# A change to a kernel

A Trainium2 kernel in raw Bass. Each change is traced through the code before it is run; then its result is given, and at the end why.

## The inputs

The reference program's inputs, by name, type and shape:

~~~text
x: float32 [256, 512]
src: int32 [8192]
dst: int32 [8192]
edge_attr_512: float32 [8192, 512]
node_vec1: float32 [256, 1]
L0_gnn_gcn_W: float32 [7, 512, 512]
L0_gnn_gcn_b: float32 [7, 512]
L0_gnn_norm_g: float32 [7, 512]
L0_gnn_norm_b: float32 [7, 512]
L0_gnn_vn_emb: float32 [512]
L0_gnn_vn_W1: float32 [6, 512, 512]
L0_gnn_vn_b1: float32 [6, 512]
L0_gnn_vn_g: float32 [6, 512]
L0_gnn_vn_beta: float32 [6, 512]
L0_gnn_vn_W2: float32 [6, 512, 512]
L0_gnn_vn_b2: float32 [6, 512]
L1_gnn_f_w1: float32 [64, 16]
L1_gnn_f_b1: float32 [16]
L1_gnn_f_w2: float32 [16, 16]
L1_gnn_f_b2: float32 [16]
L1_gnn_s1_w: float32 [4, 16, 512]
L1_gnn_s1_b: float32 [4, 512]
L1_gnn_b1_w: float32 [4, 16, 512]
L1_gnn_b1_b: float32 [4, 512]
L1_gnn_wq: float32 [4, 512, 512]
L1_gnn_bq: float32 [4, 512]
L1_gnn_wk: float32 [4, 512, 512]
L1_gnn_bk: float32 [4, 512]
L1_gnn_wv: float32 [4, 512, 512]
L1_gnn_bv: float32 [4, 512]
L1_gnn_wo: float32 [4, 512, 512]
L1_gnn_bo: float32 [4, 512]
L1_gnn_s2_w: float32 [4, 16, 512]
L1_gnn_s2_b: float32 [4, 512]
L1_gnn_b2_w: float32 [4, 16, 512]
L1_gnn_b2_b: float32 [4, 512]
L1_gnn_m_w1: float32 [4, 512, 512]
L1_gnn_m_b1: float32 [4, 512]
L1_gnn_m_w2: float32 [4, 512, 512]
L1_gnn_m_b2: float32 [4, 512]
L2_gnn_wc: float32 [512, 512]
L2_gnn_wn: float32 [512, 512]
L2_gnn_bias: float32 [512]
L3_gnn_path_coeffs: float32 [64]
L3_gnn_path_indices: int32 [64, 3]
~~~

## The kernel

This version passes the check below. Parts that the changes do not touch are left out, as marked.

~~~python
from contextlib import ExitStack
import concourse.bass as bass
import concourse.mybir as mybir
import numpy as np
F32 = mybir.dt.float32
BF16 = mybir.dt.bfloat16
I32 = mybir.dt.int32
ALU = mybir.AluOpType
ACT = mybir.ActivationFunctionType
AX = mybir.AxisListType
P = 128
N = 256
NT = N // P
D = 512
CT = D // P
E = 8192
ET = E // P
LAYERS = 7
BLOCKS = 4
HEADS = 4
DH = D // HEADS
NF = 32
NC = 16
SEGS, EXT, PATHS = 16, 32, 64
GROUPS = 5
TG = -(-ET // GROUPS)
SIZES = [min(TG, ET - g * TG) for g in range(GROUPS)]
RING = 4
EDGE_AT = [0, 3, 0, 3, 0]
SOURCE_AT = [1, 4, 2, 1, 4]
SUM_AT = [2, 1, 4, 2, 1]
SRC_CUT = 4
HOT = 4
LN_EPS = 1e-5
MSG_EPS = 1e-7
AHEAD = 2
CONSTS = 17
MASKED = -1e30
TINY = 1e-30
DEN_SCALE = float(2.0 ** 40)
DEN_SHIFT = float(40 * np.log(2.0))
DEN_TINY = float(2.0 ** -60)
TWO_PI = 2 * np.pi
PI_A = 6.28125
PI_B = float(np.floor((TWO_PI - PI_A) * 2 ** 24) / 2 ** 24)
PI_C = float(TWO_PI - PI_A - PI_B)
ROUND = 12582912.0
PI_CLIP = 3.1415925
COL_A = [("norm_g", LAYERS), ("norm_b", LAYERS), ("vn_emb", 1), ("vn_g", LAYERS - 1), ("vn_beta", LAYERS - 1)]
COL_B = [("vn_b2", LAYERS - 1), ("bq", BLOCKS), ("bk", BLOCKS), ("m_b1", BLOCKS)]
def column_table():
    at, col = {}, 0
    for name, n in COL_A + COL_B:
        at[name] = col
        col += CT * n
    return at, CT * sum(n for _, n in COL_A), CT * sum(n for _, n in COL_B)
LN_L0_LAST, LN_L1_IN, LN_BLOCK, LN_L2, LN_L3 = 7, 8, 9, 17, 18
OUT_L2, OUT_L3 = LN_L1_IN + 1, LN_L1_IN + 2
TR_BLOCK, TR_L2 = 7, 15
class Steps:
    def __init__(self, eng, sem):
        self.eng, self.sem, self.base, self.n = eng, sem, 0, 0
    def link(self, ins):
        self.n += 1
        ins.then_inc(self.sem, 1)
        self.eng.wait_ge(self.sem, self.base + self.n)
    def enter(self, it, per):
        self.outer, self.start, self.per = self.base, self.base + self.n, per
        self.base, self.n = it * per + self.start, 0
    def leave(self, times):
        assert self.n == self.per, self.n
        self.base, self.n = self.start, self.per * times
def gnn_stack_kernel(nc, A, out):
    COL, NCOL_A, NCOL_B = column_table()
    ctx = ExitStack()
    with ctx:
        def sb(name, shape, dt=F32):
            return ctx.enter_context(nc.sbuf_tensor(name, shape, dt))
        def sem(name):
            return ctx.enter_context(nc.semaphore(name))
        PS = ctx.enter_context(nc.psum_tensor("PS", [P, 8, 512], F32))
        def chunks(bank):
            return PS[:, bank:bank + 2, :].rearrange("p b (c n) -> p (b c) n", n=N)
        GW = TG * D
# ... lines 85 to 87 left out
        W = big[:, GW:GW + 6 * CT * D]
        wbuf = [W[:, i * CT * D:(i + 1) * CT * D].rearrange("p (c n) -> p c n", c=CT) for i in range(6)]
        R = big[:, 3 * GW:3 * GW + 10 * 1024]
        spare = big[:, 3 * GW + 10 * 1024:5 * GW]
        def region(k, n=1):
            return R[:, 1024 * k:1024 * (k + n)]
        def as_c(ap):
            return ap.rearrange("p (c n) -> p c n", c=CT)
        def as_t(ap):
            return ap.rearrange("p (t n) -> p t n", t=NT)
# ... lines 98 to 117 left out
        CUT = E // SRC_CUT
# ... lines 119 to 122 left out
        brow = tail[:, 0:4 * D]
# ... lines 124 to 144 left out
        ident = sb("ident", [P, P])
        ones = sb("ones", [P, P])
# ... lines 147 to 150 left out
        zero, ln_tiny, den_shift, one, ln_eps = (consts[:, i:i + 1] for i in range(5))
# ... lines 152 to 157 left out
        nwt = sb("nwt", [P, NT])
        rstd = sb("rstd", [P, NT])
        hsum = sb("hsum", [P, CT])
        vn = sb("vn", [P, CT])
        vtmp = sb("vtmp", [P, CT])
        vhid = sb("vhid", [P, CT])
        vrow = spare[0:1, N:N + D]
        vst = sb("vst", [1, 6])
        vmv = sb("vmv", [1, 2])
        vvar = sb("vvar", [1, 4])
        hmax = sb("hmax", [P, CT])
        vne = sb("vne", [P, CT])
        mmax = sb("mmax", [P, CT])
        smax = sb("smax", [P, NT * HEADS])
        nmax = sb("nmax", [P, NT * HEADS])
        den = sb("den", [P, NT * HEADS])
# ... lines 174 to 190 left out
        w_in = [sem(f"w_in{i}") for i in range(6)]
# ... lines 192 to 194 left out
        zeroed, consts_set, edges_f, hot_ready, hot_used, cnt_done, cnt_set, cntT_done, cntT_set = map(
            sem, ["zeroed", "consts_set", "edges_f", "hot_ready", "hot_used", "cnt_done", "cnt_set", "cntT_done",
                  "cntT_set"])
        par_turned, cols_set, srcT_set = map(sem, ["par_turned", "cols_set", "srcT_set"])
        angle_set, emb_set, cond_a, cond_z, cond_e, cond_s, cond_b, cond_set = map(
            sem, ["angle_set", "emb_set", "cond_a", "cond_z", "cond_e", "cond_s", "cond_b", "cond_set"])
        ln_var, ln_est, ln_out, tr_done = map(sem, ["ln_var", "ln_est", "ln_out", "tr_done"])
        bias_added = sem("bias_added")
        dve_step, act_step = sem("dve_step"), sem("act_step")
        hT_ready, vn_in, vn_hid, vn_var, vn_est, vn_row, vn_col, vn_act, vn_out = map(
            sem, ["hT_ready", "vn_in", "vn_hid", "vn_var", "vn_est", "vn_row", "vn_col", "vn_act", "vn_out"])
        m_ready, md_ready, mT_done, mdT_done, ex_ready, mex_ready, den_done, num_done, rec_est, z_ready, conv_done = map(
            sem, ["m_ready", "md_ready", "mT_done", "mdT_done", "ex_ready", "mex_ready", "den_done", "num_done",
                  "rec_est", "z_ready", "conv_done"])
        tab_done, tab_ready, y_ready, yT_ready, q_done, k_done, v_done, q_ready, k_ready, v_ready = map(
            sem, ["tab_done", "tab_ready", "y_ready", "yT_ready", "q_done", "k_done", "v_done", "q_ready", "k_ready",
                  "v_ready"])
# ... lines 212 to 218 left out
                  "tile_summed", "final"])
        block = ctx.enter_context(nc.Block())
        def halves(bank):
            return PS[:, bank, :].rearrange("p (t d) -> p t d", t=NT)
        def bias_of(i):
            k = min(i, 3)
            return brow[0:1 if i == 1 else P, k * D:(k + 1) * D]
        def rows(ap):
            return ap.rearrange("(c p) n -> p c n", p=P)
        def one_row(ap):
            return ap.rearrange("(a n) -> a n", a=1)
        def nodes(ap):
            return ap.rearrange("(t p) d -> p t d", p=P)
        @block.sync
        def _(sp):
            def load_w(i, weight, bias):
                sp.dma_start(wbuf[i], rows(weight)).then_inc(w_in[i], 16)
                if bias is not None:
                    sp.dma_start(bias_of(i), one_row(bias) if i == 1 else spread(one_row(bias))).then_inc(w_in[i], 16)
            def spread(row):
                return row.to_broadcast([P, D])
            def load_tab(i, k, b):
                ws, bs, wb, bb = [("s1_w", "s1_b", "b1_w", "b1_b"), ("s2_w", "s2_b", "b2_w", "b2_b")][i]
                sp.dma_start(tabw[0:NC, i, 0, :], A["L1_gnn_" + ws][b, :, :]).then_inc(tabw_in[i], 16)
                sp.dma_start(tabw[0:NC, i, 1, :], A["L1_gnn_" + wb][b, :, :]).then_inc(tabw_in[i], 16)
                sp.dma_start(tabw[NC:NC + 1, i, 0, :], A["L1_gnn_" + bs][bass.ds(b, 1), :]).then_inc(tabw_in[i], 16)
                sp.dma_start(tabw[NC:NC + 1, i, 1, :], A["L1_gnn_" + bb][bass.ds(b, 1), :]).then_inc(tabw_in[i], 16)
            sp.dma_start(src_i[:], A["src"].rearrange("(p t) -> p t", t=ET)).then_inc(edges_in, 16)
            sp.dma_start(dst_i[:], A["dst"].rearrange("(p t) -> p t", t=ET)).then_inc(edges_in, 16)
            sp.dma_start(emb, A["node_vec1"].rearrange("n a -> a n").to_broadcast([2 * NF, N])).then_inc(noise_in, 16)
            sp.dma_start(fw1[:], A["L1_gnn_f_w1"]).then_inc(noise_in, 16)
            sp.dma_start(fw2[:], A["L1_gnn_f_w2"]).then_inc(noise_in, 16)
# ... lines 251 to 258 left out
                    a = a.rearrange("(c p) -> c p", p=P) if n == 1 else a.rearrange("l (c p) -> (l c) p", p=P)
                    sp.dma_start(tile[r:r + CT * n, :], a).then_inc(par_in, 16)
                    r += CT * n
            sp.dma_start(path_raw[:], A["L3_gnn_path_indices"].rearrange("(a k) c -> a (k c)", a=1)).then_inc(path_in, 16)
            sp.dma_start(coef[:], one_row(A["L3_gnn_path_coeffs"]).to_broadcast([P, PATHS])).then_inc(path_in, 16)
            load_w(0, A["L0_gnn_gcn_W"][0], A["L0_gnn_gcn_b"][0])
            load_w(1, A["L0_gnn_vn_W1"][0], A["L0_gnn_vn_b1"][0])
            load_w(2, A["L0_gnn_vn_W2"][0], None)
            def load_src(c):
                sp.dma_start(src_all[:, (c % 3) * CUT:(c % 3 + 1) * CUT],
                             one_row(A["src"])[:, c * CUT:(c + 1) * CUT].to_broadcast([P, CUT])).then_inc(src_in[c], 16)
            for c in range(3):
                load_src(c)
            for k, name in enumerate(("norm_g", "norm_b")):
                sp.dma_start(gb[:, k, :], A["L0_gnn_" + name][LAYERS - 1:LAYERS, :].to_broadcast([P, D])).then_inc(gb_in, 16)
            load_w(3, A["L1_gnn_wq"][0], None)
            load_w(4, A["L1_gnn_wk"][0], None)
            load_w(5, A["L1_gnn_wv"][0], A["L1_gnn_bv"][0])
            load_tab(0, 0, 0)
            load_tab(1, 0, 0)
            sp.wait_ge(srcT_set, NT)
            load_src(3)
            def edge_group(g):
                rows_of = A["edge_attr_512"].rearrange("(p t) d -> p t d", t=ET)
                sp.dma_start(part[EDGE_AT[g]][:, 0:SIZES[g], :], rows_of[:, g * TG:g * TG + SIZES[g], :]).then_inc(x2_in[g], 16)
            def conv_weights(l):
                sp.wait_ge(conv_done, l * 2)
                sp.wait_ge(bias_added, l)
                sp.dma_start(wbuf[0], rows(A["L0_gnn_gcn_W"][bass.ds(l, 1)].rearrange("a k n -> (a k) n"))).then_inc(w_in[0], 16)
                sp.dma_start(bias_of(0), spread(A["L0_gnn_gcn_b"][bass.ds(l, 1), :])).then_inc(w_in[0], 16)
            with sp.Fori(1, LAYERS - 1) as l:
                conv_weights(l)
                sp.wait_ge(vn_hid, l)
                sp.dma_start(wbuf[1], rows(A["L0_gnn_vn_W1"][bass.ds(l, 1)].rearrange("a k n -> (a k) n"))).then_inc(w_in[1], 16)
                sp.dma_start(bias_of(1), A["L0_gnn_vn_b1"][bass.ds(l, 1), :]).then_inc(w_in[1], 16)
                sp.wait_ge(vn_out, l)
                sp.dma_start(wbuf[2], rows(A["L0_gnn_vn_W2"][bass.ds(l, 1)].rearrange("a k n -> (a k) n"))).then_inc(w_in[2], 16)
            conv_weights(LAYERS - 1)
            sp.wait_ge(srcT_set, SRC_CUT * NT)
            edge_group(0)
            sp.wait_ge(vn_hid, LAYERS - 1)
            load_w(1, A["L1_gnn_m_w1"][0], None)
            sp.wait_ge(vn_out, LAYERS - 1)
            load_w(2, A["L1_gnn_m_w2"][0], A["L1_gnn_m_b2"][0])
            sp.wait_ge(conv_done, 2 * LAYERS)
            sp.wait_ge(bias_added, LAYERS)
            load_w(0, A["L1_gnn_wo"][0], A["L1_gnn_bo"][0])
            def w_at(name, b):
                return rows(A["L1_gnn_" + name][bass.ds(b, 1)].rearrange("a k n -> (a k) n"))
            with sp.Fori(0, BLOCKS - 1) as b:
                sp.wait_ge(tab_done, b * 8 + 4)
                load_tab(0, 0, b + 1)
                sp.wait_ge(q_done, b * 2 + 2)
                sp.dma_start(wbuf[3], w_at("wq", b + 1)).then_inc(w_in[3], 16)
                sp.wait_ge(k_done, b * 2 + 2)
                sp.dma_start(wbuf[4], w_at("wk", b + 1)).then_inc(w_in[4], 16)
                sp.wait_ge(v_done, b * 2 + 2)
                sp.dma_start(wbuf[5], w_at("wv", b + 1)).then_inc(w_in[5], 16)
                sp.wait_ge(v_ready, b * 2 + 2)
                sp.dma_start(bias_of(5), spread(A["L1_gnn_bv"][bass.ds(b + 1, 1), :])).then_inc(w_in[5], 16)
                sp.wait_ge(tab_done, b * 8 + 8)
                load_tab(1, 0, b + 1)
                sp.wait_ge(proj_done, b * 2 + 2)
                sp.dma_start(wbuf[0], w_at("wo", b + 1)).then_inc(w_in[0], 16)
                sp.wait_ge(bias_added, b * 2 + (LAYERS + 1))
                sp.dma_start(bias_of(0), spread(A["L1_gnn_bo"][bass.ds(b + 1, 1), :])).then_inc(w_in[0], 16)
                sp.wait_ge(up_done, b * 2 + 2)
                sp.dma_start(wbuf[1], w_at("m_w1", b + 1)).then_inc(w_in[1], 16)
                sp.wait_ge(down_done, b * 2 + 2)
                sp.dma_start(wbuf[2], w_at("m_w2", b + 1)).then_inc(w_in[2], 16)
                sp.wait_ge(bias_added, b * 2 + (LAYERS + 2))
                sp.dma_start(bias_of(2), spread(A["L1_gnn_m_b2"][bass.ds(b + 1, 1), :])).then_inc(w_in[2], 16)
            sp.wait_ge(q_done, 2 * BLOCKS)
            load_w(3, A["L2_gnn_wn"], None)
            sp.wait_ge(v_done, 2 * BLOCKS)
            sp.wait_ge(v_ready, 2 * BLOCKS)
            load_w(5, A["L2_gnn_wc"], A["L2_gnn_bias"])
            sp.wait_ge(hs_ready, 1)
# ... lines 337 to 386 left out
        def _(act):
            steps = Steps(act, act_step)
            def rsqrt_estimate(n):
                act.wait_ge(ln_var, n + 1)
                steps.link(act.activation(lnv[:], mv[:, :, 1], ACT.Ln, bias=ln_eps))
                act.activation(est[:], lnv[:], ACT.Exp, bias=zero, scale=-0.5).then_inc(ln_est, 1)
            def turned(tr):
                for b in range(2):
                    act.wait_ge(tr_done, tr * 2 + (b + 1))
                    yield b
            act.wait_ge(consts_set, CONSTS)
            act.wait_ge(angle_set, 1)
            act.activation(emb, turns, ACT.Sin, bias=zero[0:2 * NF, :]).then_inc(emb_set, 1)
            act.preload_act_table_set("natural_log_exp_and_others")
            act.wait_ge(cond_z, 1)
            act.activation(ce, cz, ACT.Exp, bias=zero[0:NC, :], scale=-1.0).then_inc(cond_e, 1)
            def layer0(l, first):
                rsqrt_estimate(l)
                for b in turned(l):
                    for c in (2 * b, 2 * b + 1):
                        if first:
                            act.activation(hT[:, c, :], chunks(0)[:, c, :], ACT.Relu, bias=zero).then_inc(hT_ready, 1)
                        else:
                            act.activation(hT[:, c, :], chunks(0)[:, c, :], ACT.Relu,
                                           bias=cols[:, bass.ds(l * CT + (COL["norm_b"] - CT + c), 1)],
                                           scale=cols[:, bass.ds(l * CT + (COL["norm_g"] - CT + c), 1)],
                                           accum_out=hsum[:, c:c + 1]).then_inc(hT_ready, 1)
                if not first:
                    act.wait_ge(vn_var, l)
                    steps.link(act.activation(vvar[0:1, 1:2], vmv[0:1, 1:2], ACT.Ln, bias=ln_eps[0:1, :]))
                    act.activation(vvar[0:1, 2:3], vvar[0:1, 1:2], ACT.Exp, bias=zero[0:1, :], scale=-0.5).then_inc(vn_est, 1)
                for b in range(2):
                    act.wait_ge(mdT_done, l * 2 + (b + 1))
                    act.activation(ex[:, :, b * N:(b + 1) * N], halves(6 + b), ACT.Exp, bias=zero).then_inc(ex_ready, 1)
                for b in range(2):
                    act.wait_ge(den_done, l * 2 + (b + 1))
                    steps.link(act.activation(rec[:, 2 * b:2 * b + 2, :], chunks(0)[:, 2 * b:2 * b + 2, :], ACT.Ln,
                                              bias=ln_tiny, scale=DEN_SCALE))
                    act.activation(rec[:, 2 * b:2 * b + 2, :], rec[:, 2 * b:2 * b + 2, :], ACT.Exp, bias=den_shift,
                                   scale=-1.0).then_inc(rec_est, 1)
            act.wait_ge(cols_set, 2)
            layer0(0, True)
            act.wait_ge(cond_b, 1)
            act.activation(condT[0:NC, :], PS[0:NC, 7, 0:N], ACT.Identity, bias=fb[:, 1:2]).then_inc(cond_set, 1)
            with act.Fori(1, LAYERS) as l:
                steps.enter(l - 1, 4)
# ... lines 433 to 436 left out
            def table(k, part):
                for t in range(NT):
                    act.wait_ge(tab_done, k * 4 + (2 * part + t + 1))
                    act.activation(tab[:, part, t, :], PS[:, 4 + 2 * part + t, :], ACT.Identity,
                                   bias=zero if part else one).then_inc(tab_ready, 1)
            def y_turned(k):
                for b in turned(k + TR_BLOCK):
                    act.activation(hT[:, 2 * b:2 * b + 2, :], chunks(0)[:, 2 * b:2 * b + 2, :], ACT.Copy).then_inc(yT_ready, 1)
            with act.Fori(0, BLOCKS) as b:
                steps.enter(b, 2)
# ... lines 447 to 483 left out
            def x1_tile(g, j, u):
                act.wait_ge(x1_done, j + (g * TG + 1))
                act.activation(part[SOURCE_AT[g]][:, bass.ds(j, 1), :].rearrange("p a d -> p (a d)"),
                               PS[:, 2 + u, :], ACT.Copy).then_inc(x1_ready, 1)
            def x1_group(g):
                with act.Fori(0, SIZES[g] // RING) as q:
                    for u in range(RING):
                        x1_tile(g, q * RING + u, (g * TG + u) % RING)
                for j in range(SIZES[g] // RING * RING, SIZES[g]):
                    x1_tile(g, j, (g * TG + j) % RING)
            def hot(tile, u, count):
                act.activation(hotd[:, u, :], iota_f[:], ACT.Square, bias=dst_n[:, bass.ds(tile, 1)]).then_inc(hot_squared, 1)
                act.wait_ge(hot_squared, count)
                act.activation(hotd[:, u, :], hotd[:, u, :], ACT.Relu, bias=one, scale=-1.0).then_inc(hotd_ready, 1)
# ... lines 498 to 514 left out
        def _(pe):
            def mm(o, lhsT, rhs, start, stop):
                return pe.matmul(o, lhsT, rhs, start=start, stop=stop)
# ... lines 518 to 534 left out
            pe.wait_ge(emb_set, 1)
            mm(PS[0:NC, 6, 0:N], fw1[:], emb, True, True).then_inc(cond_a, 1)
            def turn(tr, ready, value):
                for t in range(NT):
                    pe.wait_ge(ready, value + (t + 1))
                    for c in range(CT):
                        ins = pe.transpose(chunks(0)[:, c, t * P:(t + 1) * P], xn[:, t, c * P:(c + 1) * P], ident[:])
                        if t == NT - 1 and c % 2:
                            ins.then_inc(tr_done, 1)
            def dense(bank, inT, i, done, ready, value):
                for t in range(NT):
                    for c in range(CT):
                        if t == 0 and c % 2 == 0 and ready is not None:
                            pe.wait_ge(ready, value + (c // 2 + 1))
                        ins = mm(PS[:, bank + t, :], inT[:, c, t * P:(t + 1) * P], wbuf[i][:, c, :], c == 0, c == CT - 1)
                    ins.then_inc(done, 1)
            def dense_T(bank, i, inT, done, ready, value):
                for o in range(CT):
                    for c in range(CT):
                        if o == 0 and c % 2 == 0 and ready is not None:
                            pe.wait_ge(ready, value + (c // 2 + 1))
                        ins = mm(chunks(bank)[:, o, :], wbuf[i][:, c, o * P:(o + 1) * P], inT[:, c, :], c == 0, c == CT - 1)
                    if o % 2:
                        ins.then_inc(done, 1)
            def layer0(l, first):
                if not first:
                    pe.wait_ge(w_in[1], l * 32)
                turn(l, ln_out, l * 2)
                if not first:
                    mm(PS[0:1, 2, :], ones[0:1, 0:1], bias_of(1), True, False)
                    pe.wait_ge(vn_in, l)
                    for c in range(CT):
                        ins = mm(PS[0:1, 2, :], vtmp[:, c:c + 1], wbuf[1][:, c, :], False, c == CT - 1)
                    ins.then_inc(vn_hid, 1)
                    pe.wait_ge(vn_row, l)
                    for c in range(CT):
                        ins = mm(PS[:, 3, c:c + 1], vrow[0:1, c * P:(c + 1) * P], ones[0:1, 0:1], True, True)
                    ins.then_inc(vn_col, 1)
                    pe.wait_ge(w_in[2], l * 16)
                    pe.wait_ge(vn_act, l)
                    for o in range(CT):
                        for c in range(CT):
                            ins = mm(PS[:, 3, CT + o:CT + o + 1], wbuf[2][:, c, o * P:(o + 1) * P], vhid[:, c:c + 1],
                                     c == 0, c == CT - 1)
                    ins.then_inc(vn_out, 1)
                for b in range(2):
                    for val, bank, ready, done in ((m, 4, m_ready, mT_done), (md, 6, md_ready, mdT_done)):
                        pe.wait_ge(ready, l * 2 + (b + 1))
                        for c in range(2):
                            for t in range(NT):
                                ins = pe.transpose(halves(bank + b)[:, t, c * P:(c + 1) * P],
                                                   val[:, 2 * b + c, t * P:(t + 1) * P], ident[:])
                        ins.then_inc(done, 1)
                for val, bank, ready, done in ((ex, 0, ex_ready, den_done), (mex, 2, mex_ready, num_done)):
                    for c in range(CT):
                        if c % 2 == 0:
                            pe.wait_ge(ready, l * 2 + (c // 2 + 1))
                        for t in range(NT):
                            ins = mm(chunks(bank)[:, c, :], val[:, t, c * P:(c + 1) * P], cnt[:, t, :], t == 0, t == NT - 1)
                        if c % 2:
                            ins.then_inc(done, 1)
                pe.wait_ge(w_in[0], l * 32 + 32)
                for b in range(2):
                    pe.wait_ge(z_ready, l * 2 + (b + 1))
                    for t in range(NT):
                        for c in (2 * b, 2 * b + 1):
                            ins = mm(PS[:, 4 + t, :], z[:, c, t * P:(t + 1) * P], wbuf[0][:, c, :], c == 0, c == CT - 1)
                        if b:
                            ins.then_inc(conv_done, 1)
            pe.wait_ge(cols_set, 4)
            layer0(0, True)
            pe.wait_ge(cond_s, 1)
            mm(PS[0:NC, 7, 0:N], fw2[:], cz, True, True).then_inc(cond_b, 1)
            with pe.Fori(1, LAYERS) as l:
                layer0(l, False)
            def table(k, i, b):
                pe.wait_ge(tabw_in[i], b * 64 + 64)
                for j in range(4):
                    t = j % 2
                    mm(PS[:, 4 + j, :], condT[:, t * P:(t + 1) * P], tabw[:, i, j // 2, :], True, True).then_inc(tab_done, 1)
            pe.wait_ge(cond_set, 1)
            pe.wait_ge(ln_out, LN_L1_IN * 2 + 2)
            with pe.Fori(0, BLOCKS) as b:
                table(b * 2, 0, b)
                turn(b * 2 + TR_BLOCK, y_ready, b * 4)
                pe.wait_ge(w_in[3], b * 16 + 16)
                dense_T(2, 3, hT, q_done, yT_ready, b * 4)
# ... lines 622 to 644 left out
                for hd in range(HEADS):
# ... lines 646 to 651 left out
                    if hd % 2:
                        ins.then_inc(o_done, 1)
                pe.wait_ge(w_in[0], b * 32 + (LAYERS + 1) * 32)
                dense(2, oT, 0, proj_done, o_ready, b * 2)
                table(b * 2 + 1, 1, b)
                turn(b * 2 + (TR_BLOCK + 1), y_ready, b * 4 + 2)
                pe.wait_ge(w_in[1], b * 16 + ((LAYERS - 1) * 32 + 16))
                dense_T(2, 1, hT, up_done, yT_ready, b * 4 + 2)
                pe.wait_ge(w_in[2], b * 32 + ((LAYERS - 1) * 16 + 32))
                pe.wait_ge(up_ready, b * 4 + 4)
                dense(0, mT, 2, down_done, None, 0)
            turn(TR_L2, ln_out, OUT_L2 * 2)
            pe.wait_ge(w_in[3], 16 * (BLOCKS + 1))
            dense(2, hT, 3, beta_done, yT_ready, 4 * BLOCKS)
            pe.wait_ge(w_in[5], 32 * (BLOCKS + 1))
            dense(4, hT, 5, alpha_done, None, 0)
            pe.wait_ge(beta_ready, 2)
            for s in range(NT):
                for t in range(NT):
                    ins = mm(PS[:, 6 + s, :], cntT[:, t, s * P:(s + 1) * P], v[:, t, :], t == 0, t == NT - 1)
                ins.then_inc(gamma_done, 1)
            def gather(g, j, u, first):
                tile = j + g * TG
                if not first:
                    pe.wait_ge(x1_ready, j + (g * TG + 1 - RING))
                for s in range(NT):
                    for k in range(3):
                        ins = mm(PS[:, 2 + u, :], srcT[:, s, bass.ds(tile * P, P)], hs[:, k, s, :],
                                 s == 0 and k == 0, s == NT - 1 and k == 2)
                ins.then_inc(x1_done, 1)
            def gather_group(g):
                start = 0
                if g == 0:
                    for j in range(RING):
                        gather(g, j, j, True)
                    start = 1
                with pe.Fori(start, SIZES[g] // RING) as q:
                    for u in range(RING):
                        gather(g, q * RING + u, (g * TG + u) % RING, False)
                for j in range(SIZES[g] // RING * RING, SIZES[g]):
                    gather(g, j, (g * TG + j) % RING, False)
            def add_tile(g, j, u):
                pe.wait_ge(hotd_ready, j + (g * TG + 1))
                for t in range(NT):
                    ins = pe.matmul(PS[:, t, :], hotd[:, u, t * P:(t + 1) * P],
                                    part[SUM_AT[g]][:, bass.ds(j, 1), :].rearrange("p a d -> p (a d)"),
                                    start=False, stop=True, skip_group_check=True)
                ins.then_inc(tile_summed, 1)
            def sum_group(g):
                pe.wait_ge(path_step, (g + 1) * 2 * PATHS)
                with pe.Fori(0, SIZES[g] // RING) as q:
                    for u in range(RING):
                        add_tile(g, q * RING + u, (g * TG + u) % RING)
                for j in range(SIZES[g] // RING * RING, SIZES[g]):
                    add_tile(g, j, (g * TG + j) % RING)
# ... lines 707 to 715 left out
        def _(dve):
# ... lines 717 to 719 left out
            def carry():
                carried.append(0)
                dve.memset(idle[0:1, len(carried):len(carried) + 1], 0.0)
            def newton(y, a, w, o):
                link(dve.tensor_tensor(a, y, y, ALU.mult))
                link(dve.tensor_tensor(a, a, w, ALU.mult))
                link(dve.tensor_scalar(a, a, -0.5, 1.5, ALU.mult, ALU.add))
                link(dve.tensor_tensor(o, y, a, ALU.mult))
            def stats(t, inp):
                return dve.bn_stats(st[:, t, :], inp[:, t, :])
            def variance(n):
                carry()
                for t in range(NT):
                    ins = dve.bn_aggr(mv[:, t, :], st[:, t, :])
                ins.then_inc(ln_var, 1)
                dve.wait_ge(ln_var, n + 1)
                dve.tensor_scalar(var[:], mv[:, :, 1], LN_EPS, None, ALU.add)
            def refine(n):
                dve.wait_ge(ln_est, n + 1)
                newton(est[:], nwt[:], var[:], rstd[:])
            def take_stats(inp):
                for t in range(NT):
                    ins = stats(t, inp)
                link(ins)
            def layer_norm(n, inp):
                variance(n)
                refine(n)
                for t in range(NT):
                    dve.tensor_scalar(xn[:, t, :], inp[:, t, :], mv[:, t, 0:1], rstd[:, t:t + 1],
                                      ALU.subtract, ALU.mult).then_inc(ln_out, 1)
            def residual(bank, done, value):
                for t in range(NT):
                    dve.wait_ge(done, value + (t + 1))
                    link(dve.tensor_tensor(h[:, t, :], PS[:, bank + t, :], h[:, t, :], ALU.add))
                    ins = stats(t, h)
                link(ins)
            def add_bias(i, to):
                for t in range(NT):
                    ins = dve.tensor_tensor(to[:, t, :], to[:, t, :], bias_of(i), ALU.add)
                ins.then_inc(bias_added, 1)
# ... lines 760 to 773 left out
            dve.tensor_copy(dst_f[:], dst_i[:]).then_inc(edges_f, 1)
            dve.tensor_scalar(dst_n[:], dst_i[:], -1.0, None, ALU.mult).then_inc(edges_f, 1)
            dve.memset(PS[:, 2:4, :], 0.0).then_inc(edges_f, 1)
            dve.wait_ge(edges_f, 4)
            def hot(tile, k):
                dve.tensor_scalar(hot_s[:, k, :], iota_b[:], src_f[:, bass.ds(tile, 1)], None, ALU.is_equal).then_inc(hot_ready, 1)
                dve.tensor_scalar(hot_d[:, k, :], iota_b[:], dst_f[:, bass.ds(tile, 1)], None, ALU.is_equal).then_inc(hot_ready, 1)
            for k in range(HOT):
                hot(k, k)
# ... lines 783 to 800 left out
            dve.wait_ge(path_in, 32)
            dve.wait_ge(path_clear, 1)
            table = path[0:1, :].rearrange("a (r k) -> a r k", k=4)
            raw = path_raw[0:1, :].rearrange("a (r k) -> a r k", k=3)
            dve.tensor_scalar(table[:, 0:PATHS, 0:2], raw[:, :, 0:2], EXT, None, ALU.mult)
            link(dve.tensor_scalar(table[:, AHEAD:, 2:3], raw[:, :, 2:3], EXT, None, ALU.mult))
            dve.wait_ge(cond_a, 1)
            dve.tensor_scalar(cz, PS[0:NC, 6, 0:N], fb[:, 0:1], None, ALU.add).then_inc(cond_z, 1)
            def layer0(l, first):
                layer_norm(l, x if first else h)
                dve.wait_ge(hT_ready, l * CT + CT)
                if first:
                    link(dve.tensor_copy(vn[:], cols[:, COL["vn_emb"]:COL["vn_emb"] + CT]))
                    dve.tensor_reduce(hmax[:], hT[:], AX.X, ALU.max)
                else:
                    def par(name):
                        return cols[:, bass.ds(l * CT + (COL[name] - CT), CT)]
                    dve.tensor_tensor(vtmp[:], hsum[:], vn[:], ALU.add).then_inc(vn_in, 1)
                    link(dve.tensor_reduce(hmax[:], hT[:], AX.X, ALU.max))
                    dve.wait_ge(w_in[0], l * 32 + 32)
                    carry()
                    add_bias(0, h)
                    dve.wait_ge(vn_hid, l)
                    link(dve.bn_stats(vst[:], PS[0:1, 2, :]))
                    carry()
                    dve.bn_aggr(vmv[:], vst[:]).then_inc(vn_var, 1)
                    dve.wait_ge(vn_var, l)
                    dve.tensor_scalar(vvar[0:1, 0:1], vmv[0:1, 1:2], LN_EPS, None, ALU.add)
                    dve.wait_ge(vn_est, l)
                    newton(vvar[0:1, 2:3], vvar[0:1, 3:4], vvar[0:1, 0:1], vvar[0:1, 1:2])
                    dve.tensor_scalar(vrow[:], PS[0:1, 2, :], vmv[0:1, 0:1], vvar[0:1, 1:2],
                                      ALU.subtract, ALU.mult).then_inc(vn_row, 1)
                    dve.wait_ge(vn_col, l)
                    link(dve.tensor_tensor(vhid[:], PS[:, 3, 0:CT], par("vn_g"), ALU.mult))
                    link(dve.tensor_tensor(vhid[:], vhid[:], par("vn_beta"), ALU.add))
                    dve.tensor_scalar(vhid[:], vhid[:], 0.0, None, ALU.max).then_inc(vn_act, 1)
                    dve.wait_ge(vn_out, l)
                    link(dve.tensor_tensor(vn[:], PS[:, 3, CT:2 * CT], par("vn_b2"), ALU.add))
                link(dve.tensor_scalar(vne[:], vn[:], MSG_EPS, None, ALU.add))
                dve.tensor_tensor(mmax[:], hmax[:], vne[:], ALU.add)
                for b in range(2):
                    for c in (2 * b, 2 * b + 1):
                        ins = dve.tensor_scalar(m[:, c, :], hT[:, c, :], vne[:, c:c + 1], MSG_EPS, ALU.add, ALU.max)
                    ins.then_inc(m_ready, 1)
                    dve.wait_ge(m_ready, l * 2 + (b + 1))
                    if b == 0:
                        link(dve.tensor_scalar(mmax[:], mmax[:], MSG_EPS, None, ALU.max))
# ... lines 848 to 852 left out
                for b in range(2):
                    half = slice(b * N, (b + 1) * N)
                    dve.wait_ge(mT_done, l * 2 + (b + 1))
                    dve.wait_ge(ex_ready, l * 2 + (b + 1))
                    dve.tensor_tensor(mex[:, :, half], halves(4 + b), ex[:, :, half], ALU.mult).then_inc(mex_ready, 1)
                for b in range(2):
                    two = slice(2 * b, 2 * b + 2)
# ... lines 860 to 864 left out
                    link(dve.tensor_tensor(z[:, two, :], chunks(2)[:, two, :], z[:, two, :], ALU.mult))
                    dve.tensor_tensor(z[:, two, :], hv[:, two, :], z[:, two, :], ALU.subtract).then_inc(z_ready, 1)
                if first:
                    dve.wait_ge(cond_e, 1)
                    dve.wait_ge(cond_z, 1)
                    link(dve.tensor_scalar(ce, ce, 1.0, None, ALU.add))
                    link(dve.reciprocal(ce, ce))
                    dve.tensor_tensor(cz, cz, ce, ALU.mult).then_inc(cond_s, 1)
                    dve.wait_ge(w_in[0], 32)
                    for t in range(NT):
                        dve.wait_ge(conv_done, t + 1)
                        ins = dve.tensor_tensor(h[:, t, :], PS[:, 4 + t, :], bias_of(0), ALU.add)
                    ins.then_inc(bias_added, 1)
                    dve.wait_ge(bias_added, 1)
                    take_stats(h)
                else:
                    residual(4, conv_done, l * 2)
            dve.wait_ge(x_in, 16)
            take_stats(x)
            layer0(0, True)
            with dve.Fori(1, LAYERS) as l:
                steps.enter(l - 1, 24)
                layer0(l, False)
            steps.leave(LAYERS - 1)
            layer_norm(LN_L0_LAST, h)
            dve.wait_ge(ln_out, LN_L0_LAST * 2 + 2)
            dve.wait_ge(gb_in, 32)
            for k, op in ((0, ALU.mult), (1, ALU.add)):
# ... lines 893 to 901 left out
            def cond_norm(k):
                variance(k + LN_BLOCK)
                for t in range(NT):
                    dve.wait_ge(tab_ready, k * 4 + (t + 1))
                    ins = dve.scalar_tensor_tensor(out=xn[:, t, :], in0=h[:, t, :], scalar=mv[:, t, 0:1],
                                                   in1=tab[:, 0, t, :], op0=ALU.subtract, op1=ALU.mult)
                link(ins)
                refine(k + LN_BLOCK)
                for t in range(NT):
                    dve.wait_ge(tab_ready, k * 4 + (t + 3))
                    dve.scalar_tensor_tensor(out=xn[:, t, :], in0=xn[:, t, :], scalar=rstd[:, t:t + 1],
                                             in1=tab[:, 1, t, :], op0=ALU.mult, op1=ALU.add).then_inc(y_ready, 1)
            with dve.Fori(0, BLOCKS) as b:
                steps.enter(b, 24)
                cond_norm(b * 2)
                dve.wait_ge(w_in[0], b * 32 + (LAYERS + 1) * 32)
                carry()
                add_bias(0, h)
                for hd in range(HEADS):
                    dve.wait_ge(k_done, b * 2 + (hd // 2 + 1))
                    dve.tensor_scalar(kT[:, hd, :], chunks(4)[:, hd, :], cols[:, bass.ds(b * CT + (COL["bk"] + hd), 1)],
                                      None, ALU.add).then_inc(k_ready, 1)
# ... lines 924 to 1023 left out
_OUTS = [((N, D), "float32")]
def kernel(**inputs):
# ... lines 1026 to 1031 left out
    for name in inputs:
        a = _np.ascontiguousarray(inputs[name])
        arrays[f"in_{name}_dram"] = a
        args[name] = nc.dram_tensor(f"in_{name}_dram", a.shape, _mybir.dt.from_np(a.dtype), kind="ExternalInput").ap()
    shape, dtype = _OUTS[0]
    out = nc.dram_tensor("out_0_dram", shape, _mybir.dt.from_np(_np.dtype(dtype)), kind="ExternalOutput").ap()
# ... lines 1038 to 1041 left out
~~~

## The check

Each version is built for the chip and then run in the instruction-level simulator with its race detector on. The run must end, and the outputs must be finite and agree with the reference within bounds. A version can fail by a data race, a semaphore race, a deadlock, NaN or inf, wrong values, a read of memory that it has not written, or a refusal by the build. The simulator fills memory that was never written with NaN and refuses most reads of bytes that still belong to an earlier tile.

## Change 1, to the kernel above

~~~diff
--- before.py
+++ after.py
@@ -47,7 +47,7 @@
 ROUND = 12582912.0
 PI_CLIP = 3.1415925
 COL_A = [("norm_g", LAYERS), ("norm_b", LAYERS), ("vn_emb", 1), ("vn_g", LAYERS - 1), ("vn_beta", LAYERS - 1)]
-COL_B = [("vn_b2", LAYERS - 1), ("bq", BLOCKS), ("bk", BLOCKS), ("m_b1", BLOCKS)]
+COL_B = [("vn_b1", LAYERS - 1), ("vn_b2", LAYERS - 1), ("bq", BLOCKS), ("bk", BLOCKS), ("m_b1", BLOCKS)]
 def column_table():
     at, col = {}, 0
     for name, n in COL_A + COL_B:
@@ -55,6 +55,7 @@
         col += CT * n
     return at, CT * sum(n for _, n in COL_A), CT * sum(n for _, n in COL_B)
 LN_L0_LAST, LN_L1_IN, LN_BLOCK, LN_L2, LN_L3 = 7, 8, 9, 17, 18
+W1_BANKS, W2_BANKS = (2, 3, 6, 7), (4, 5, 6, 7)
 OUT_L2, OUT_L3 = LN_L1_IN + 1, LN_L1_IN + 2
 TR_BLOCK, TR_L2 = 7, 15
 class Steps:
@@ -161,10 +162,12 @@
         vn = sb("vn", [P, CT])
         vtmp = sb("vtmp", [P, CT])
         vhid = sb("vhid", [P, CT])
-        vrow = spare[0:1, N:N + D]
-        vst = sb("vst", [1, 6])
-        vmv = sb("vmv", [1, 2])
-        vvar = sb("vvar", [1, 4])
+        vcen = sb("vcen", [P, CT])
+        vsq = sb("vsq", [P, CT])
+        vsum = sb("vsum", [P, 2])
+        vvar = sb("vvar", [P, 4])
+        scrap = region(1, 2).rearrange("p (o d) -> p o d", o=CT)
+        w1T, w2T = wbuf[3], wbuf[4]
         hmax = sb("hmax", [P, CT])
         vne = sb("vne", [P, CT])
         mmax = sb("mmax", [P, CT])
@@ -201,8 +204,10 @@
         ln_var, ln_est, ln_out, tr_done = map(sem, ["ln_var", "ln_est", "ln_out", "tr_done"])
         bias_added = sem("bias_added")
         dve_step, act_step = sem("dve_step"), sem("act_step")
-        hT_ready, vn_in, vn_hid, vn_var, vn_est, vn_row, vn_col, vn_act, vn_out = map(
-            sem, ["hT_ready", "vn_in", "vn_hid", "vn_var", "vn_est", "vn_row", "vn_col", "vn_act", "vn_out"])
+        w1_turned, w1T_set, w2_turned, w2T_set = map(sem, ["w1_turned", "w1T_set", "w2_turned", "w2T_set"])
+        hT_ready, vn_in, vn_spread, vn_sum, vn_mean, vn_squares, vn_var, vn_est, vn_act, vn_act_spread = map(
+            sem, ["hT_ready", "vn_in", "vn_spread", "vn_sum", "vn_mean", "vn_squares", "vn_var", "vn_est", "vn_act",
+                  "vn_act_spread"])
         m_ready, md_ready, mT_done, mdT_done, ex_ready, mex_ready, den_done, num_done, rec_est, z_ready, conv_done = map(
             sem, ["m_ready", "md_ready", "mT_done", "mdT_done", "ex_ready", "mex_ready", "den_done", "num_done",
                   "rec_est", "z_ready", "conv_done"])
@@ -222,7 +227,7 @@
             return PS[:, bank, :].rearrange("p (t d) -> p t d", t=NT)
         def bias_of(i):
             k = min(i, 3)
-            return brow[0:1 if i == 1 else P, k * D:(k + 1) * D]
+            return brow[:, k * D:(k + 1) * D]
         def rows(ap):
             return ap.rearrange("(c p) n -> p c n", p=P)
         def one_row(ap):
@@ -234,7 +239,7 @@
             def load_w(i, weight, bias):
                 sp.dma_start(wbuf[i], rows(weight)).then_inc(w_in[i], 16)
                 if bias is not None:
-                    sp.dma_start(bias_of(i), one_row(bias) if i == 1 else spread(one_row(bias))).then_inc(w_in[i], 16)
+                    sp.dma_start(bias_of(i), spread(one_row(bias))).then_inc(w_in[i], 16)
             def spread(row):
                 return row.to_broadcast([P, D])
             def load_tab(i, k, b):
@@ -262,7 +267,7 @@
             sp.dma_start(path_raw[:], A["L3_gnn_path_indices"].rearrange("(a k) c -> a (k c)", a=1)).then_inc(path_in, 16)
             sp.dma_start(coef[:], one_row(A["L3_gnn_path_coeffs"]).to_broadcast([P, PATHS])).then_inc(path_in, 16)
             load_w(0, A["L0_gnn_gcn_W"][0], A["L0_gnn_gcn_b"][0])
-            load_w(1, A["L0_gnn_vn_W1"][0], A["L0_gnn_vn_b1"][0])
+            load_w(1, A["L0_gnn_vn_W1"][0], None)
             load_w(2, A["L0_gnn_vn_W2"][0], None)
             def load_src(c):
                 sp.dma_start(src_all[:, (c % 3) * CUT:(c % 3 + 1) * CUT],
@@ -271,8 +276,6 @@
                 load_src(c)
             for k, name in enumerate(("norm_g", "norm_b")):
                 sp.dma_start(gb[:, k, :], A["L0_gnn_" + name][LAYERS - 1:LAYERS, :].to_broadcast([P, D])).then_inc(gb_in, 16)
-            load_w(3, A["L1_gnn_wq"][0], None)
-            load_w(4, A["L1_gnn_wk"][0], None)
             load_w(5, A["L1_gnn_wv"][0], A["L1_gnn_bv"][0])
             load_tab(0, 0, 0)
             load_tab(1, 0, 0)
@@ -288,18 +291,21 @@
                 sp.dma_start(bias_of(0), spread(A["L0_gnn_gcn_b"][bass.ds(l, 1), :])).then_inc(w_in[0], 16)
             with sp.Fori(1, LAYERS - 1) as l:
                 conv_weights(l)
-                sp.wait_ge(vn_hid, l)
+                sp.wait_ge(w1_turned, l * CT)
                 sp.dma_start(wbuf[1], rows(A["L0_gnn_vn_W1"][bass.ds(l, 1)].rearrange("a k n -> (a k) n"))).then_inc(w_in[1], 16)
-                sp.dma_start(bias_of(1), A["L0_gnn_vn_b1"][bass.ds(l, 1), :]).then_inc(w_in[1], 16)
-                sp.wait_ge(vn_out, l)
+                sp.wait_ge(w2_turned, l * CT)
                 sp.dma_start(wbuf[2], rows(A["L0_gnn_vn_W2"][bass.ds(l, 1)].rearrange("a k n -> (a k) n"))).then_inc(w_in[2], 16)
             conv_weights(LAYERS - 1)
             sp.wait_ge(srcT_set, SRC_CUT * NT)
             edge_group(0)
-            sp.wait_ge(vn_hid, LAYERS - 1)
+            sp.wait_ge(w1_turned, (LAYERS - 1) * CT)
             load_w(1, A["L1_gnn_m_w1"][0], None)
-            sp.wait_ge(vn_out, LAYERS - 1)
+            sp.wait_ge(w2_turned, (LAYERS - 1) * CT)
             load_w(2, A["L1_gnn_m_w2"][0], A["L1_gnn_m_b2"][0])
+            sp.wait_ge(vn_sum, LAYERS - 1)
+            load_w(3, A["L1_gnn_wq"][0], None)
+            sp.wait_ge(m_ready, 2 * LAYERS)
+            load_w(4, A["L1_gnn_wk"][0], None)
             sp.wait_ge(conv_done, 2 * LAYERS)
             sp.wait_ge(bias_added, LAYERS)
             load_w(0, A["L1_gnn_wo"][0], A["L1_gnn_bo"][0])
@@ -400,8 +406,16 @@
             act.preload_act_table_set("natural_log_exp_and_others")
             act.wait_ge(cond_z, 1)
             act.activation(ce, cz, ACT.Exp, bias=zero[0:NC, :], scale=-1.0).then_inc(cond_e, 1)
+            def turned_weights(l, wT, banks, turned_w, wT_set, outs):
+                for o in outs:
+                    act.wait_ge(turned_w, l * CT + (o + 1 - CT))
+                    act.activation(wT[:, o, :], PS[:, banks[o], :], ACT.Copy).then_inc(wT_set, 1)
             def layer0(l, first):
+                if not first:
+                    turned_weights(l, w1T, W1_BANKS, w1_turned, w1T_set, (0, 1))
                 rsqrt_estimate(l)
+                if not first:
+                    turned_weights(l, w1T, W1_BANKS, w1_turned, w1T_set, (2, 3))
                 for b in turned(l):
                     for c in (2 * b, 2 * b + 1):
                         if first:
@@ -412,9 +426,10 @@
                                            scale=cols[:, bass.ds(l * CT + (COL["norm_g"] - CT + c), 1)],
                                            accum_out=hsum[:, c:c + 1]).then_inc(hT_ready, 1)
                 if not first:
+                    turned_weights(l, w2T, W2_BANKS, w2_turned, w2T_set, range(CT))
                     act.wait_ge(vn_var, l)
-                    steps.link(act.activation(vvar[0:1, 1:2], vmv[0:1, 1:2], ACT.Ln, bias=ln_eps[0:1, :]))
-                    act.activation(vvar[0:1, 2:3], vvar[0:1, 1:2], ACT.Exp, bias=zero[0:1, :], scale=-0.5).then_inc(vn_est, 1)
+                    steps.link(act.activation(vvar[:, 1:2], PS[:, 1, 0:1], ACT.Ln, bias=ln_eps, scale=1.0 / D))
+                    act.activation(vvar[:, 2:3], vvar[:, 1:2], ACT.Exp, bias=zero, scale=-0.5).then_inc(vn_est, 1)
                 for b in range(2):
                     act.wait_ge(mdT_done, l * 2 + (b + 1))
                     act.activation(ex[:, :, b * N:(b + 1) * N], halves(6 + b), ACT.Exp, bias=zero).then_inc(ex_ready, 1)
@@ -557,26 +572,31 @@
                     if o % 2:
                         ins.then_inc(done, 1)
             def layer0(l, first):
+                def turn_weights(i, banks, done):
+                    for o in range(CT):
+                        for c in range(CT):
+                            ins = pe.transpose(PS[:, banks[o], c * P:(c + 1) * P], wbuf[i][:, c, o * P:(o + 1) * P], ident[:])
+                        ins.then_inc(done, 1)
+                def spread_column(bank, col, done):
+                    for c in range(CT):
+                        ins = mm(PS[:, bank, c * P:(c + 1) * P], col[:, c:c + 1].to_broadcast([P, P]), ident[:], True, True)
+                    ins.then_inc(done, 1)
                 if not first:
-                    pe.wait_ge(w_in[1], l * 32)
+                    pe.wait_ge(w_in[1], l * 16)
+                    turn_weights(1, W1_BANKS, w1_turned)
                 turn(l, ln_out, l * 2)
                 if not first:
-                    mm(PS[0:1, 2, :], ones[0:1, 0:1], bias_of(1), True, False)
+                    pe.wait_ge(w1T_set, l * CT)
                     pe.wait_ge(vn_in, l)
-                    for c in range(CT):
-                        ins = mm(PS[0:1, 2, :], vtmp[:, c:c + 1], wbuf[1][:, c, :], False, c == CT - 1)
-                    ins.then_inc(vn_hid, 1)
-                    pe.wait_ge(vn_row, l)
-                    for c in range(CT):
-                        ins = mm(PS[:, 3, c:c + 1], vrow[0:1, c * P:(c + 1) * P], ones[0:1, 0:1], True, True)
-                    ins.then_inc(vn_col, 1)
+                    spread_column(2, vtmp, vn_spread)
                     pe.wait_ge(w_in[2], l * 16)
+                    turn_weights(2, W2_BANKS, w2_turned)
+                    pe.wait_ge(vn_sum, l)
+                    mm(PS[:, 0, 0:1], ones[:], vsum[:, 0:1], True, True).then_inc(vn_mean, 1)
+                    pe.wait_ge(vn_squares, l)
+                    mm(PS[:, 1, 0:1], ones[:], vsum[:, 1:2], True, True).then_inc(vn_var, 1)
                     pe.wait_ge(vn_act, l)
-                    for o in range(CT):
-                        for c in range(CT):
-                            ins = mm(PS[:, 3, CT + o:CT + o + 1], wbuf[2][:, c, o * P:(o + 1) * P], vhid[:, c:c + 1],
-                                     c == 0, c == CT - 1)
-                    ins.then_inc(vn_out, 1)
+                    spread_column(3, vhid, vn_act_spread)
                 for b in range(2):
                     for val, bank, ready, done in ((m, 4, m_ready, mT_done), (md, 6, md_ready, mdT_done)):
                         pe.wait_ge(ready, l * 2 + (b + 1))
@@ -605,6 +625,7 @@
             layer0(0, True)
             pe.wait_ge(cond_s, 1)
             mm(PS[0:NC, 7, 0:N], fw2[:], cz, True, True).then_inc(cond_b, 1)
+            pe.wait_ge(cond_set, 1)
             with pe.Fori(1, LAYERS) as l:
                 layer0(l, False)
             def table(k, i, b):
@@ -612,7 +633,6 @@
                 for j in range(4):
                     t = j % 2
                     mm(PS[:, 4 + j, :], condT[:, t * P:(t + 1) * P], tabw[:, i, j // 2, :], True, True).then_inc(tab_done, 1)
-            pe.wait_ge(cond_set, 1)
             pe.wait_ge(ln_out, LN_L1_IN * 2 + 2)
             with pe.Fori(0, BLOCKS) as b:
                 table(b * 2, 0, b)
@@ -655,7 +675,7 @@
                 dense(2, oT, 0, proj_done, o_ready, b * 2)
                 table(b * 2 + 1, 1, b)
                 turn(b * 2 + (TR_BLOCK + 1), y_ready, b * 4 + 2)
-                pe.wait_ge(w_in[1], b * 16 + ((LAYERS - 1) * 32 + 16))
+                pe.wait_ge(w_in[1], b * 16 + LAYERS * 16)
                 dense_T(2, 1, hT, up_done, yT_ready, b * 4 + 2)
                 pe.wait_ge(w_in[2], b * 32 + ((LAYERS - 1) * 16 + 32))
                 pe.wait_ge(up_ready, b * 4 + 4)
@@ -804,6 +824,11 @@
             raw = path_raw[0:1, :].rearrange("a (r k) -> a r k", k=3)
             dve.tensor_scalar(table[:, 0:PATHS, 0:2], raw[:, :, 0:2], EXT, None, ALU.mult)
             link(dve.tensor_scalar(table[:, AHEAD:, 2:3], raw[:, :, 2:3], EXT, None, ALU.mult))
+            def vn_product(bank, wT):
+                for o in range(CT):
+                    ins = dve.tensor_tensor_reduce(out=scrap[:, o, :], in0=PS[:, bank, :], in1=wT[:, o, :], scale=1.0,
+                                                   scalar=0.0, op0=ALU.mult, op1=ALU.add, accum_out=vhid[:, o:o + 1])
+                link(ins)
             dve.wait_ge(cond_a, 1)
             dve.tensor_scalar(cz, PS[0:NC, 6, 0:N], fb[:, 0:1], None, ALU.add).then_inc(cond_z, 1)
             def layer0(l, first):
@@ -817,25 +842,28 @@
                         return cols[:, bass.ds(l * CT + (COL[name] - CT), CT)]
                     dve.tensor_tensor(vtmp[:], hsum[:], vn[:], ALU.add).then_inc(vn_in, 1)
                     link(dve.tensor_reduce(hmax[:], hT[:], AX.X, ALU.max))
-                    dve.wait_ge(w_in[0], l * 32 + 32)
-                    carry()
-                    add_bias(0, h)
-                    dve.wait_ge(vn_hid, l)
-                    link(dve.bn_stats(vst[:], PS[0:1, 2, :]))
-                    carry()
-                    dve.bn_aggr(vmv[:], vst[:]).then_inc(vn_var, 1)
+                    dve.wait_ge(vn_spread, l)
+                    dve.wait_ge(w1T_set, l * CT)
+                    vn_product(2, w1T)
+                    link(dve.tensor_tensor(vhid[:], vhid[:], par("vn_b1"), ALU.add))
+                    dve.tensor_reduce(vsum[:, 0:1], vhid[:], AX.X, ALU.add).then_inc(vn_sum, 1)
+                    dve.wait_ge(vn_mean, l)
+                    link(dve.scalar_tensor_tensor(out=vcen[:], in0=PS[:, 0, 0:1].to_broadcast([P, CT]), scalar=-1.0 / D,
+                                                  in1=vhid[:], op0=ALU.mult, op1=ALU.add))
+                    dve.tensor_tensor_reduce(out=vsq[:], in0=vcen[:], in1=vcen[:], scale=1.0, scalar=0.0,
+                                             op0=ALU.mult, op1=ALU.add, accum_out=vsum[:, 1:2]).then_inc(vn_squares, 1)
                     dve.wait_ge(vn_var, l)
-                    dve.tensor_scalar(vvar[0:1, 0:1], vmv[0:1, 1:2], LN_EPS, None, ALU.add)
+                    link(dve.tensor_scalar(vvar[:, 0:1], PS[:, 1, 0:1], 1.0 / D, LN_EPS, ALU.mult, ALU.add))
                     dve.wait_ge(vn_est, l)
-                    newton(vvar[0:1, 2:3], vvar[0:1, 3:4], vvar[0:1, 0:1], vvar[0:1, 1:2])
-                    dve.tensor_scalar(vrow[:], PS[0:1, 2, :], vmv[0:1, 0:1], vvar[0:1, 1:2],
-                                      ALU.subtract, ALU.mult).then_inc(vn_row, 1)
-                    dve.wait_ge(vn_col, l)
-                    link(dve.tensor_tensor(vhid[:], PS[:, 3, 0:CT], par("vn_g"), ALU.mult))
+                    newton(vvar[:, 2:3], vvar[:, 3:4], vvar[:, 0:1], rstd[:, 0:1])
+                    link(dve.scalar_tensor_tensor(out=vhid[:], in0=vcen[:], scalar=rstd[:, 0:1], in1=par("vn_g"),
+                                                  op0=ALU.mult, op1=ALU.mult))
                     link(dve.tensor_tensor(vhid[:], vhid[:], par("vn_beta"), ALU.add))
                     dve.tensor_scalar(vhid[:], vhid[:], 0.0, None, ALU.max).then_inc(vn_act, 1)
-                    dve.wait_ge(vn_out, l)
-                    link(dve.tensor_tensor(vn[:], PS[:, 3, CT:2 * CT], par("vn_b2"), ALU.add))
+                    dve.wait_ge(vn_act_spread, l)
+                    dve.wait_ge(w2T_set, l * CT)
+                    vn_product(3, w2T)
+                    link(dve.tensor_tensor(vn[:], vhid[:], par("vn_b2"), ALU.add))
                 link(dve.tensor_scalar(vne[:], vn[:], MSG_EPS, None, ALU.add))
                 dve.tensor_tensor(mmax[:], hmax[:], vne[:], ALU.add)
                 for b in range(2):
@@ -878,12 +906,16 @@
                     dve.wait_ge(bias_added, 1)
                     take_stats(h)
                 else:
+                    dve.wait_ge(w_in[0], l * 32 + 32)
+                    carry()
+                    add_bias(0, h)
+                    dve.wait_ge(bias_added, l + 1)
                     residual(4, conv_done, l * 2)
             dve.wait_ge(x_in, 16)
             take_stats(x)
             layer0(0, True)
             with dve.Fori(1, LAYERS) as l:
-                steps.enter(l - 1, 24)
+                steps.enter(l - 1, 28)
                 layer0(l, False)
             steps.leave(LAYERS - 1)
             layer_norm(LN_L0_LAST, h)
~~~

### Trace

1. Hunks in order.
- `COL_B` gains `vn_b1`. `W1_BANKS` (2,3,6,7) and `W2_BANKS` (4,5,6,7) are new.
- `vrow`, `vst`, `vmv` go. `vcen`, `vsq`, `vsum`, a wider `vvar`, `scrap` on region 1-2, and `w1T`/`w2T` on `wbuf[3]`/`wbuf[4]` come.
- Semaphores for turned weights and spread columns replace `vn_hid`, `vn_row`, `vn_col`, `vn_out`.
- The `vn_b1` row DMA goes. `bias_of` is always full height. The `wq` and `wk` loads move late.
- ACT copies turned weights and computes Ln from `PS[:, 1, 0:1]`.
- PE turns weights, spreads columns and sums with `ones`. `cond_set` is awaited before the loop. The `w_in[1]` waits change.
- DVE uses `vn_product`. `add_bias` moves to the layer end. Steps per layer go from 24 to 28.

2. Columns. `COL_B` was 72 rows and becomes 24+24+16+16+16 = 96, within 128 partitions. For l=1, `par("vn_b1")` starts at its base; for l=6 it starts at base+20 and ends at base+24. The `par_in` wait and the parameter-loading head are left out, so nothing is concluded from them.

3. `w_in[1]`. The first load gives 16, and five loop loads give 96 by layer 6. PE waits for 16, 32 and 96 at l=1, 2, 6. `m_w1` makes 112, which is `LAYERS * 16` at b=0. Each reload follows `w1_turned >= l * CT`, i.e. 4, 12 at l=3, 20 at l=5, so only one DMA is in flight. `w_in[2]` gives 96 the same way, then 128 after `m_w2` and its bias, which is 6*16+32. Closed.

4. Late loads. Can `wq` overwrite `w1T` while it is read? `vn_sum` reaches 6 only in layer 6, after `vn_product(2, w1T)` was linked. `wk` waits for `m_ready` 14, reached after `vn_product(3, w2T)` of layer 6. PE's `w_in[3] >= 16` in block 0 still counts the first load. In address, `wbuf[3]` starts at 6656+6144 and edge group 0 uses part 0. Closed.

5. Step counts. Per DVE layer one link goes (`bn_stats`) and five come: two `vn_product`, the `vn_b1` add, `vcen` and `vvar`. The scale of `vhid` replaces one. 24-1+5 = 28. ACT has one rsqrt link, one `vvar` link and two `rec` links, which is 4. Closed.

6. Banks for W1. Do PE's writes to 2,3,6,7 at layer start meet old readers? PE has waited for the second `z_ready`, after DVE read chunks(2). It has waited for both `ex_ready`, after ACT read 6 and 7. At l=1, bank 7 also held the cond product; the moved `pe.wait_ge(cond_set, 1)` orders ACT's read. Closed.

7. Banks for W2. Banks 4,5 were last read by DVE at the end of the layer before (`residual`, or at l=1 layer 0's add of `bias_of(0)`), which precedes `ln_out` of this layer, awaited in `turn`. Banks 6,7 hold W1 chunks until `w1T_set >= l * CT`, awaited before the turn of W2. The m and md transposes follow `m_ready`, which DVE gives after `w2T_set`. Banks 2 and 3 take the spreads after `w1T_set`. Closed.

8. Deadlock? ACT copies W1 chunks 0,1, waits for `ln_var`, copies 2,3, makes hT, then copies W2. PE turns W1 with no ACT wait, turns xn, waits for `w1T_set`, then for `vn_in`. DVE reaches `ln_var` and `vn_in` without W2. `vn_sum`, `vn_mean`, `vn_squares`, `vn_var`, `vn_est`, `vn_act`, `vn_act_spread` form a chain with no cycle.

9. Values. A turned block puts outputs on partitions and inputs on the free axis. `spread_column` yields out[m,n] = col[n], so `vn_product` is W.T times the vector. `ones` sums 128 partitions of 4 columns, 512 values, scaled by 1/D. Ln uses scale 1/D and bias eps, as the Newton operand does. `tensor_tensor_reduce` has one PSUM input, which the Trainium skill (PSUM page) allows. Where `ones` is filled is left out.

10. Reused bytes. PE reads `vhid` for the spread; DVE overwrites it only after `vn_act_spread`. `rstd[:, 0:1]` is rewritten after xn was made, in DVE order with links between. `vsum` column 1 is written after `vn_mean`, and column 0 of the next layer much later. ACT rewrites `w1T` in layer l after PE passed the previous `z_ready`, so DVE's reads are done. Who else owns region 1-2 is left out; nothing printed shows a clash.

11. Bias move. DVE waits for `w_in[0] >= l * 32 + 32`, adds, waits for `bias_added >= l + 1`, then enters `residual`. SP's `conv_weights(l)` wants `bias_added >= l`, supplied by layer l-1. After layer 6 the count is 7, as the `wo` load wants. The sum on h is unchanged, since xn was already made.

12. Banks 0 and 1. The mean matmul follows `vn_in`, after all hT reads. After `vn_var`, ACT's Ln and DVE's `tensor_scalar` both read `PS[:, 1, 0:1]` with nothing between them. The Trainium skill (PSUM page) says even read with read in one bank and quadrant collides on silicon. Both are reads of the same finished value, so no result depends on their order. A race detector over memory contents has no write to pair there; one that also checks read-read bank use would object. This stays open as a risk. The next write of bank 1 is the den matmul, after `ex_ready`, behind both reads.

13. Weighing. Counts, slots, banks and values close. The riskiest new access is the shared read of bank 1; its data is closed by `vn_var`, while its concurrency is not. With no unordered write found, a pass is the more likely forecast, with a bank conflict as the main alternative.

Verdict before the run: it passes the check (chance of passing: 62 in 100).

### Result

The version failed with a data race.

~~~text
PsumBankConflict: PSUM bank conflict (core 0): Activation READ(PS) and the earlier DVE READ(PS) both use PSUM bank 1, partitions 0-31, and nothing orders them: the earlier instruction is DVE instruction #227 and engine Activation is only synchronized with DVE instructions through #226.
Prior Instruction I-2900 : DVE TensorScalarPtr wait:S[vn_var]>=R[DVE_DVE___fori_2828_i_snap_2831] out=[dt.float32@vvar_set:[[4, 128], [1, 1]]] in=[dt.float32@PS_set+512:[[4096, 128], [1, 1]], 0.001953125, 0.00001] op0=AluOpType.mult reverse0=False op1=AluOpType.add reverse1=False apply_transpose=False is_tensor_scalar_addr=False is_scalar_tensor_tensor=False is_tensor_tensor_scan=False negate_second_output=False  update:S[dve_step]++1
Current Instruction I-400 : ACT Activation wait:S[vn_var]>=R[Activation_Activation___fori_304_i_snap_307] out=[dt.float32@vvar_set+1:[[4, 128], [1, 1]]] in=[dt.float32@PS_set+512:[[4096, 128], [1, 1]], dt.float32@consts_set+4:[[5, 128], [1, 1]], 0.001953125, 0] func=ActivationFunctionType.Ln  update:S[act_step]++1
~~~

## Trying a fix

Step 12 found this. DVE #227, I-2900, is the `tensor_scalar` on `PS[:, 1, 0:1]`; I-400 is ACT's Ln on the same bank 1. Both wait only for `vn_var`. The two reads need an order, and `vn_est`, which follows the linked Ln, already supplies one.

~~~diff
--- before.py
+++ after.py
@@ -854,6 +854,6 @@
                                              op0=ALU.mult, op1=ALU.add, accum_out=vsum[:, 1:2]).then_inc(vn_squares, 1)
                     dve.wait_ge(vn_var, l)
+                    dve.wait_ge(vn_est, l)
                     link(dve.tensor_scalar(vvar[:, 0:1], PS[:, 1, 0:1], 1.0 / D, LN_EPS, ALU.mult, ALU.add))
-                    dve.wait_ge(vn_est, l)
                     newton(vvar[:, 2:3], vvar[:, 3:4], vvar[:, 0:1], rstd[:, 0:1])
                     link(dve.scalar_tensor_tensor(out=vhid[:], in0=vcen[:], scalar=rstd[:, 0:1], in1=par("vn_g"),
~~~

ACT's Exp raises `vn_est` only after the Ln is linked, so the DVE read of bank 1 now follows the ACT read. ACT needs nothing from that DVE instruction, so no cycle arises, and the 28 steps stay. The den matmul still follows both reads. The main risk is a second fault that the first hid, most likely `scrap` on region 1-2, whose other owners are left out. Chance of passing: 72 in 100.

The patched version passed the check.

The run confirms that waiting for `vn_est` before the DVE read closes the conflict, and that nothing else fails the check; the patched version was not run on a chip. It cures the fault: bank 1 is read by ACT, then by DVE. It gives up the overlap of the DVE `tensor_scalar` with ACT's Ln and Exp. The forecast's worry over `scrap` was a guess at left-out lines; the check reported nothing there.

## Why change 1 failed

The deciding rule is in the Trainium skill's PSUM page: two engines may not use one bank and quadrant together, reads included. Before the change these lines kept it: DVE alone read the row in bank 2, raised `vn_var` on its `bn_aggr`, and ACT took the variance from `vmv` in SBUF. The change moved `vn_var` to PE's matmul and pointed both engines at bank 1. That page measured read pairs raising `PSUM_COLLISION`, with wrong data mostly returned. A chip is exposed whenever the two short reads overlap; how often they would was not run.

The trace in hindsight. Step 12 found the exact pair and then let it go: "A race detector over memory contents has no write to pair there". It had just cited that page for read against read. What the detector covers was assumed, although the rule goes by bank and quadrant, not by values. "No result depends on their order" misses the point on silicon, where colliding readers mostly get wrong data.

The printed code settled the ordering: the same PE increment meets both `act.wait_ge(vn_var, l)` and `dve.wait_ge(vn_var, l)`, and no semaphore runs between the two reads. Step 13 then weighed "no unordered write found" above that and forecast a pass. Its claim that banks close was false for bank 1.

The recounts hold: 72 to 96 columns, `w_in[1]` at 112, `w_in[2]` at 128, and 24 - 1 + 5 = 28 links, which the patched version keeps.

To carry over. When a change lets two of PE, ACT and DVE reach PSUM with no order between them, as one matmul's increment does here for ACT and DVE, check whether both touch the same PSUM bank and quadrant. Even two reads of finished data there need an order; otherwise they must use different banks or quadrants, or one engine must pass the value on through SBUF.
